# Transformer block over 16 NCHW images (channel attention, then a depthwise-conv FFN): the look-ahead section of the image and band loop

A Trainium2 kernel in Tile, reviewed for correctness before it was run.

## The reference

~~~python
import numpy as np
import jax
import jax.numpy as jnp
def _softmax(x, axis=-1):
    return jax.nn.softmax(x, axis=axis)
def _gelu(x):
    return jax.nn.gelu(x, approximate=True)
def _silu(x):
    return jax.nn.silu(x)
def _sigmoid(x):
    return jax.nn.sigmoid(x)
def _layernorm(x, axis=-1, eps=1e-5):
    m = jnp.mean(x, axis=axis, keepdims=True)
    v = jnp.var(x, axis=axis, keepdims=True)
    return (x - m) / jnp.sqrt(v + eps)
def _scatter_add(tgt, idx, src, axis=0):
    return tgt.at[idx].add(src)
def _segment_sum(src, seg, n):
    return jax.ops.segment_sum(src, seg, n)
kernel_name = 'mk_conv_seq_d1_conv_nchw128_649724'
def setup_inputs(seed: int = 0):
    np.random.seed(seed)
    _w = jnp.asarray
    def _rec_inputs():
        import jax
        import jax.numpy as jnp
        _gk = jax.random.key(seed)
        x = -0.0003482 + 1 * jax.random.normal(jax.random.fold_in(_gk, 1), (16, 128, 96, 96), jnp.float32)
        return x
    x = _rec_inputs()
    def _L0_conv_setup():
        import jax, jax.numpy as jnp
        import numpy as np
        from jax import lax
        B, C, H, W = (16, 128, 96, 96)
        HEADS = 8
        HEAD_DIM = C // HEADS
        HID = 4 * C
        EPS = 1e-05
        def _layernorm(x, w, b):
            mu = jnp.mean(x, axis=-1, keepdims=True)
            var = jnp.mean(jnp.square(x - mu), axis=-1, keepdims=True)
            return (x - mu) / jnp.sqrt(var + EPS) * w + b
        def _l2norm(x):
            n = jnp.sqrt(jnp.sum(jnp.square(x), axis=-1, keepdims=True))
            return x / jnp.maximum(n, 1e-12)
        def _attention(xn, wq, wk, wv, wp):
            b, h, w, c = xn.shape
            q = xn @ wq.T
            k = xn @ wk.T
            v = xn @ wv.T
            def split(t):
                return t.reshape(b, h * w, HEADS, HEAD_DIM).transpose(0, 2, 3, 1)
            q, k, v = (split(q), split(k), split(v))
            q = _l2norm(q)
            k = _l2norm(k)
            scale = HEAD_DIM ** (-0.5)
            attn = jnp.einsum('bhcn,bhdn->bhcd', q, k) * scale
            attn = jax.nn.softmax(attn, axis=-1)
            out = jnp.einsum('bhcd,bhdn->bhcn', attn, v)
            out = out.transpose(0, 3, 1, 2).reshape(b, h, w, c)
            return out @ wp.T
        def _ffn(xn_nchw, w_in, w_dw, w_out):
            h1 = jnp.einsum('bchw,oc->bohw', xn_nchw, w_in[:, :, 0, 0])
            h2 = lax.conv_general_dilated(h1, w_dw, window_strides=(1, 1), padding=((1, 1), (1, 1)), dimension_numbers=('NCHW', 'OIHW', 'NCHW'), feature_group_count=HID)
            h3 = jax.nn.gelu(h2, approximate=False)
            return jnp.einsum('bchw,oc->bohw', h3, w_out[:, :, 0, 0])
        key = jax.random.key(seed)
        ks = jax.random.split(key, 12)
        def lin(k, o, i):
            return (jax.random.normal(k, (o, i), jnp.float32) / np.sqrt(i)).astype(jnp.float32)
        return {'x': jax.random.normal(ks[0], (B, C, H, W), jnp.float32), 'ln1_w': jnp.ones((C,), jnp.float32), 'ln1_b': jnp.zeros((C,), jnp.float32), 'wq': lin(ks[1], C, C), 'wk': lin(ks[2], C, C), 'wv': lin(ks[3], C, C), 'wp': lin(ks[4], C, C), 'ln2_w': jnp.ones((C,), jnp.float32), 'ln2_b': jnp.zeros((C,), jnp.float32), 'w_in': (jax.random.normal(ks[5], (HID, C, 1, 1), jnp.float32) / np.sqrt(C)).astype(jnp.float32), 'w_dw': (jax.random.normal(ks[6], (HID, 1, 3, 3), jnp.float32) / 3.0).astype(jnp.float32), 'w_out': (jax.random.normal(ks[7], (C, HID, 1, 1), jnp.float32) / np.sqrt(HID)).astype(jnp.float32)}
    _L0_conv_all = _L0_conv_setup()
    _L0_conv_in = {k: v for k, v in _L0_conv_all.items() if k in ('ln1_w', 'ln1_b', 'wq', 'wk', 'wv', 'wp', 'ln2_w', 'ln2_b', 'w_in', 'w_dw', 'w_out', )}
    del _L0_conv_all
    return {
        "x": x,
        "L0_conv_ln1_w": _L0_conv_in["ln1_w"],
        "L0_conv_ln1_b": _L0_conv_in["ln1_b"],
        "L0_conv_wq": _L0_conv_in["wq"],
        "L0_conv_wk": _L0_conv_in["wk"],
        "L0_conv_wv": _L0_conv_in["wv"],
        "L0_conv_wp": _L0_conv_in["wp"],
        "L0_conv_ln2_w": _L0_conv_in["ln2_w"],
        "L0_conv_ln2_b": _L0_conv_in["ln2_b"],
        "L0_conv_w_in": _L0_conv_in["w_in"],
        "L0_conv_w_dw": _L0_conv_in["w_dw"],
        "L0_conv_w_out": _L0_conv_in["w_out"],
    }
def reference(x, L0_conv_ln1_w, L0_conv_ln1_b, L0_conv_wq, L0_conv_wk, L0_conv_wv, L0_conv_wp, L0_conv_ln2_w, L0_conv_ln2_b, L0_conv_w_in, L0_conv_w_dw, L0_conv_w_out):
    import jax
    import jax.numpy as jnp
    def _L0_conv_ref(x, ln1_w, ln1_b, wq, wk, wv, wp, ln2_w, ln2_b, w_in, w_dw, w_out):
        import jax, jax.numpy as jnp
        import numpy as np
        from jax import lax
        B, C, H, W = (16, 128, 96, 96)
        HEADS = 8
        HEAD_DIM = C // HEADS
        HID = 4 * C
        EPS = 1e-05
        def _layernorm(x, w, b):
            mu = jnp.mean(x, axis=-1, keepdims=True)
            var = jnp.mean(jnp.square(x - mu), axis=-1, keepdims=True)
            return (x - mu) / jnp.sqrt(var + EPS) * w + b
        def _l2norm(x):
            n = jnp.sqrt(jnp.sum(jnp.square(x), axis=-1, keepdims=True))
            return x / jnp.maximum(n, 1e-12)
        def _attention(xn, wq, wk, wv, wp):
            b, h, w, c = xn.shape
            q = xn @ wq.T
            k = xn @ wk.T
            v = xn @ wv.T
            def split(t):
                return t.reshape(b, h * w, HEADS, HEAD_DIM).transpose(0, 2, 3, 1)
            q, k, v = (split(q), split(k), split(v))
            q = _l2norm(q)
            k = _l2norm(k)
            scale = HEAD_DIM ** (-0.5)
            attn = jnp.einsum('bhcn,bhdn->bhcd', q, k) * scale
            attn = jax.nn.softmax(attn, axis=-1)
            out = jnp.einsum('bhcd,bhdn->bhcn', attn, v)
            out = out.transpose(0, 3, 1, 2).reshape(b, h, w, c)
            return out @ wp.T
        def _ffn(xn_nchw, w_in, w_dw, w_out):
            h1 = jnp.einsum('bchw,oc->bohw', xn_nchw, w_in[:, :, 0, 0])
            h2 = lax.conv_general_dilated(h1, w_dw, window_strides=(1, 1), padding=((1, 1), (1, 1)), dimension_numbers=('NCHW', 'OIHW', 'NCHW'), feature_group_count=HID)
            h3 = jax.nn.gelu(h2, approximate=False)
            return jnp.einsum('bchw,oc->bohw', h3, w_out[:, :, 0, 0])
        x_hwc = x.transpose(0, 2, 3, 1)
        xn1 = _layernorm(x_hwc, ln1_w, ln1_b)
        attn_out = _attention(xn1, wq, wk, wv, wp)
        x = x + attn_out.transpose(0, 3, 1, 2)
        x_hwc = x.transpose(0, 2, 3, 1)
        xn2 = _layernorm(x_hwc, ln2_w, ln2_b).transpose(0, 3, 1, 2)
        x = x + _ffn(xn2, w_in, w_dw, w_out)
        return x
    def _gn(v, G=32, eps=1e-5):
        B_, C_, H_, W_ = v.shape
        g = v.reshape(B_, G, C_ // G, H_, W_)
        m = jnp.mean(g, axis=(2, 3, 4), keepdims=True)
        s = jnp.var(g, axis=(2, 3, 4), keepdims=True)
        return ((g - m) / jnp.sqrt(s + eps)).reshape(v.shape)
    def _ln_c(v, eps=1e-6):
        m = jnp.mean(v, axis=1, keepdims=True)
        s = jnp.var(v, axis=1, keepdims=True)
        return (v - m) / jnp.sqrt(s + eps)
    def _ln_t(v, eps=1e-5):
        m = jnp.mean(v, axis=-1, keepdims=True)
        s = jnp.var(v, axis=-1, keepdims=True)
        return (v - m) / jnp.sqrt(s + eps)
    def _to_tokens(v):
        B_, C_, H_, W_ = v.shape
        return v.reshape(B_, C_, H_ * W_).transpose(0, 2, 1)
    def _from_tokens(t, like):
        B_, C_, H_, W_ = like.shape
        return t.transpose(0, 2, 1).reshape(B_, C_, H_, W_)
    x = _L0_conv_ref(x, L0_conv_ln1_w, L0_conv_ln1_b, L0_conv_wq, L0_conv_wk, L0_conv_wv, L0_conv_wp, L0_conv_ln2_w, L0_conv_ln2_b, L0_conv_w_in, L0_conv_w_dw, L0_conv_w_out)
    return x
~~~

## The kernel before

This version gave wrong values:

~~~text
output 0 (16, 128, 96, 96): relative error 2.167e+00 (under 2e-2 is asked for); farthest at (7, 28, 92, 64): 13.673600196838379 for 0.7020483016967773
~~~

~~~python
from contextlib import ExitStack
import concourse.bass as bass
import concourse.tile as tile
from concourse import mybir
from concourse.masks import make_block_diagonal, make_identity
from concourse._compat import with_exitstack
F32 = mybir.dt.float32
AF = mybir.ActivationFunctionType
ALU = mybir.AluOpType
AX = mybir.AxisListType
PSUM = bass.MemoryType.PSUM
HEADS = 8
EPS = 1e-5
UR = 4
BR = 12
PE_CHUNK = 3
@with_exitstack
def tile_restormer_block(
    ctx: ExitStack,
    tc: tile.TileContext,
    x: bass.AP,
    ln1_w: bass.AP,
    ln1_b: bass.AP,
    wq: bass.AP,
    wk: bass.AP,
    wv: bass.AP,
    wp: bass.AP,
    ln2_w: bass.AP,
    ln2_b: bass.AP,
    w_in: bass.AP,
    w_dw: bass.AP,
    w_out: bass.AP,
    out: bass.AP,
):
    nc = tc.nc
    B, C, H, W = x.shape
    P = 128
    HID = w_in.shape[0]
    NCH = HID // P
    NB, NU, UPB = H // BR, H // UR, BR // UR
    UT = UR * W
    TPU = UT // P
    NTOK = H * W
    HP, WP = H + 2, W + 2
    D = C // HEADS
    assert C == P and UT % P == 0 and H % BR == 0 and NCH == 4
    xv = x.rearrange("b c h w -> b c (h w)")
    ov = out.rearrange("b c h w -> b c (h w)")
    const = ctx.enter_context(tc.tile_pool(name="const", bufs=1))
    xpool = ctx.enter_context(tc.tile_pool(name="xpool", bufs=NB + 5))
    p_tr = ctx.enter_context(tc.tile_pool(name="p_tr", bufs=2, space=PSUM))
    p_h = ctx.enter_context(tc.tile_pool(name="p_h", bufs=3, space=PSUM))
    p_o = ctx.enter_context(tc.tile_pool(name="p_o", bufs=2, space=PSUM))
    p_g = ctx.enter_context(tc.tile_pool(name="p_g", bufs=1, space=PSUM))
    xbs = {}
    def load_band(i, b):
        t = xpool.tile([P, BR * W], F32, tag="xb", name=f"xb_{i}_{b}")
        nc.sync.dma_start(out=t, in_=xv[i, :, b * BR * W : (b + 1) * BR * W])
        xbs[i, b] = t
    ident = const.tile([P, P], F32, name="ident")
    make_identity(nc, ident)
    blocks = const.tile([P, P], F32, name="blocks")
    make_block_diagonal(nc, blocks, D)
    ones = const.tile([P, 1], F32, name="ones")
    nc.gpsimd.memset(ones, 1.0)
    mhalf = const.tile([P, 4], F32, name="mhalf")
    nc.gpsimd.memset(mhalf, -0.5)
    def column(v, name):
        t = const.tile([P, 1], F32, name=name)
        nc.scalar.dma_start(out=t, in_=v.rearrange("(c o) -> c o", o=1))
        return t
    w1, b1 = column(ln1_w, "w1"), column(ln1_b, "b1")
    w2, b2 = column(ln2_w, "w2"), column(ln2_b, "b2")
    wv_sb = const.tile([P, P], F32, name="wv_sb")
    nc.scalar.dma_start(out=wv_sb, in_=wv)
    dw = const.tile([P, NCH, 9], F32, name="dw")
    nc.scalar.dma_start(out=dw, in_=w_dw.rearrange("(n p) o kh kw -> p n (o kh kw)", p=P))
    wqkT = const.tile([P, 2 * P], F32, name="wqkT")
    cqk = const.tile([1, 2 * P], F32, name="cqk")
    wpT = const.tile([P, P], F32, name="wpT")
    winT = const.tile([P, NCH - 1, P], F32, name="winT")
    woutT = const.tile([P, NCH, P], F32, name="woutT")
    comp = const.tile([P, 9, P], F32, name="comp")
    for b in range(NB):
        load_band(0, b)
    with tc.tile_pool(name="setup", bufs=1) as sp, tc.tile_pool(name="setup2", bufs=2) as sp2:
        wqk_sb = sp.tile([P, 2, P], F32, name="wqk_sb")
        nc.scalar.dma_start(out=wqk_sb[:, 0, :], in_=wq)
        nc.scalar.dma_start(out=wqk_sb[:, 1, :], in_=wk)
        wp_sb = sp.tile([P, P], F32, name="wp_sb")
        nc.scalar.dma_start(out=wp_sb, in_=wp)
        win_sb = sp.tile([P, NCH, P], F32, name="win_sb")
        nc.scalar.dma_start(out=win_sb, in_=w_in.rearrange("(n p) c kh kw -> p n (c kh kw)", p=P))
        wout_sb = sp.tile([P, HID], F32, name="wout_sb")
        nc.scalar.dma_start(out=wout_sb, in_=w_out.rearrange("c j kh kw -> c (j kh kw)"))
        def transposed(dst, src):
            pt = p_tr.tile([P, P], F32, tag="tr", name="pt")
            nc.tensor.transpose(pt, src, ident)
            nc.vector.tensor_copy(dst, pt)
        wqkT0 = sp.tile([P, 2 * P], F32, name="wqkT0")
        for z in range(2):
            transposed(wqkT0[:, z * P : (z + 1) * P], wqk_sb[:, z, :])
        nc.vector.tensor_scalar(wqkT, wqkT0, w1, None, ALU.mult)
        pc = p_tr.tile([1, 2 * P], F32, tag="tr", name="pc")
        nc.tensor.matmul(pc, lhsT=b1, rhs=wqkT0, start=True, stop=True)
        nc.vector.tensor_copy(cqk, pc)
        transposed(wpT, wp_sb)
        for n in range(NCH):
            if n != PE_CHUNK:
                transposed(winT[:, n, :], win_sb[:, n, :])
            transposed(woutT[:, n, :], wout_sb[:, n * P : (n + 1) * P])
        for t in range(9):
            wt = sp2.tile([P, P], F32, tag="wt", name="wt")
            nc.vector.tensor_scalar(
                wt, win_sb[:, PE_CHUNK, :], dw[:, PE_CHUNK, t : t + 1], None, ALU.mult
            )
            transposed(comp[:, t, :], wt)
    pad = ctx.enter_context(tc.tile_pool(name="pad", bufs=1))
    xns = [pad.tile([P, HP, WP], F32, tag=f"xn{k}", name=f"xn{k}") for k in range(min(B, 2))]
    for xn in xns:
        nc.gpsimd.memset(xn[:, 0, :], 0.0)
        nc.gpsimd.memset(xn[:, HP - 1, :], 0.0)
        nc.gpsimd.memset(xn[:, 1 : HP - 1, 0:1], 0.0)
        nc.gpsimd.memset(xn[:, 1 : HP - 1, WP - 1 : WP], 0.0)
    small = ctx.enter_context(tc.tile_pool(name="small", bufs=4))
    xhp = ctx.enter_context(tc.tile_pool(name="xhp", bufs=3))
    att = ctx.enter_context(tc.tile_pool(name="att", bufs=1))
    keep = ctx.enter_context(tc.tile_pool(name="keep", bufs=2))
    h1p = ctx.enter_context(tc.tile_pool(name="h1p", bufs=2))
    h3p = ctx.enter_context(tc.tile_pool(name="h3p", bufs=2 * NCH))
    def interior(i, u):
        return xns[i % 2][:, 1 + u * UR : 1 + (u + 1) * UR, 1 : 1 + W]
    def rows(t):
        return t.rearrange("p (r w) -> p r w", w=W)
    def x_unit(i, u):
        b, s = divmod(u, UPB)
        return xbs[i, b][:, s * UT : (s + 1) * UT]
    def normalised(xt, name):
        pT = p_tr.tile([P, TPU, P], F32, tag="tr", name=f"pT_{name}")
        for j in range(TPU):
            nc.tensor.transpose(pT[:, j, :], xt[:, j * P : (j + 1) * P], ident)
        st = small.tile([P, TPU, 6], F32, tag="st", name=f"st_{name}")
        mv = small.tile([P, TPU, 2], F32, tag="mv", name=f"mv_{name}")
        for j in range(TPU):
            nc.vector.bn_stats(st[:, j, :], pT[:, j, :])
            nc.vector.bn_aggr(mv[:, j, :], st[:, j, :])
        ve = small.tile([P, TPU], F32, tag="ve", name=f"ve_{name}")
        nc.vector.tensor_scalar(ve, mv[:, :, 1], EPS, None, ALU.add)
        rstd = small.tile([P, TPU], F32, tag="rstd", name=f"rstd_{name}")
        nc.gpsimd.tensor_tensor(rstd, ve, mhalf[:, :TPU], ALU.pow)
        nb = small.tile([P, TPU], F32, tag="nb", name=f"nb_{name}")
        nc.vector.scalar_tensor_tensor(nb, mv[:, :, 0], -1.0, rstd, ALU.mult, ALU.mult)
        zT = xhp.tile([P, TPU, P], F32, tag="zT", name=f"zT_{name}")
        for j in range(TPU):
            nc.scalar.activation(
                zT[:, j, :], pT[:, j, :], AF.Identity,
                bias=nb[:, j : j + 1], scale=rstd[:, j : j + 1],
            )
        pB = p_tr.tile([P, UT], F32, tag="tr", name=f"pB_{name}")
        for j in range(TPU):
            nc.tensor.transpose(pB[:, j * P : (j + 1) * P], zT[:, j, :], ident)
        return zT, pB
    grams, sums, mats = {}, {}, {}
    def ln1_unit(i, u):
        if u == 0:
            grams[i] = p_g.tile([P, P], F32, tag="g", name=f"g_{i}")
            sums[i] = keep.tile([P, NU], F32, tag="sums", name=f"sums_{i}")
        zT, pB = normalised(x_unit(i, u), f"a{i}_{u}")
        for j in range(TPU):
            nc.tensor.matmul(
                grams[i], lhsT=zT[:, j, :], rhs=zT[:, j, :],
                start=(u == 0 and j == 0), stop=(u == NU - 1 and j == TPU - 1),
            )
        nc.scalar.activation(
            interior(i, u), rows(pB), AF.Identity, accum_out=sums[i][:, u : u + 1]
        )
    def attention(i):
        def sb(shape, tag, pool=att):
            return pool.tile(shape, F32, tag=tag, name=f"{tag}_{i}")
        def ps(shape, tag):
            return p_tr.tile(shape, F32, tag="tr", name=f"{tag}_{i}")
        s = sb([P, 1], "s")
        nc.vector.tensor_reduce(s, sums[i], AX.X, ALU.add)
        g = sb([P, P], "gsb")
        nc.vector.tensor_copy(g, grams[i])
        ps_s = ps([1, P], "ps_s")
        nc.tensor.matmul(ps_s, lhsT=s, rhs=ident, start=True, stop=True)
        srow = sb([1, P], "srow")
        nc.vector.tensor_copy(srow, ps_s)
        ps_u = ps([P, 2 * P], "ps_u")
        nc.tensor.matmul(ps_u, lhsT=g, rhs=wqkT, start=True, stop=False)
        nc.tensor.matmul(ps_u, lhsT=srow, rhs=cqk, start=False, stop=True)
        u = sb([P, 2 * P], "u")
        nc.vector.tensor_copy(u, ps_u)
        ps_r = ps([1, 2 * P], "ps_r")
        nc.tensor.matmul(ps_r, lhsT=s, rhs=wqkT, start=True, stop=True)
        srqk = sb([1, 2 * P], "srqk")
        nc.vector.scalar_tensor_tensor(srqk, cqk, float(NTOK), ps_r, ALU.mult, ALU.add)
        prod = sb([P, 2 * P], "prod")
        nc.vector.tensor_mul(prod, u, wqkT)
        prow = sb([1, 2 * P], "prow")
        nc.vector.tensor_mul(prow, srqk, cqk)
        ps_n = ps([P, 2], "ps_n")
        for z in range(2):
            zs = slice(z * P, (z + 1) * P)
            nc.tensor.matmul(ps_n[:, z : z + 1], lhsT=prod[:, zs], rhs=ones, start=True, stop=False)
            nc.tensor.matmul(
                ps_n[:, z : z + 1], lhsT=prow[:, zs], rhs=ones[0:1, :], start=False, stop=True
            )
        n2 = sb([P, 2], "n2")
        nc.vector.tensor_scalar(n2, ps_n, 1e-24, None, ALU.max)
        rn = sb([P, 2], "rn")
        nc.gpsimd.tensor_tensor(rn, n2, mhalf[:, :2], ALU.pow)
        rq = sb([P, 1], "rq")
        nc.vector.tensor_scalar(rq, rn[:, 0:1], float(D) ** -0.5, None, ALU.mult)
        ps_kq = ps([P, P], "ps_kq")
        nc.tensor.matmul(ps_kq, lhsT=u[:, P:], rhs=wqkT[:, :P], start=True, stop=False)
        nc.tensor.matmul(ps_kq, lhsT=srqk[:, P:], rhs=cqk[:, :P], start=False, stop=True)
        kq = sb([P, P], "kq")
        nc.vector.tensor_scalar(kq, ps_kq, rn[:, 1:2], None, ALU.mult)
        ps_qk = ps([P, P], "ps_qk")
        nc.tensor.transpose(ps_qk, kq, ident)
        e = sb([P, P], "e")
        nc.scalar.activation(e, ps_qk, AF.Exp, scale=rq)
        em = sb([P, P], "em")
        nc.vector.tensor_mul(em, e, blocks)
        den = sb([P, 1], "den")
        nc.vector.tensor_reduce(den, em, AX.X, ALU.add)
        rden = sb([P, 1], "rden")
        nc.vector.reciprocal(rden, den)
        a = sb([P, P], "a")
        nc.vector.tensor_scalar(a, em, rden, None, ALU.mult)
        ps_y = ps([P, P], "ps_y")
        nc.tensor.matmul(ps_y, lhsT=a, rhs=wpT, start=True, stop=True)
        y = sb([P, P], "y")
        nc.vector.tensor_copy(y, ps_y)
        ps_m = ps([P, P], "ps_m")
        nc.tensor.matmul(ps_m, lhsT=wv_sb, rhs=y, start=True, stop=True)
        mT = sb([P, P], "mT")
        nc.vector.tensor_copy(mT, ps_m)
        mwT = sb([P, P], "mwT", keep)
        nc.vector.tensor_scalar(mwT, ps_m, w1, None, ALU.mult)
        ps_d = ps([P, 1], "ps_d")
        nc.tensor.matmul(ps_d, lhsT=mT, rhs=b1, start=True, stop=True)
        d = sb([P, 1], "d", keep)
        nc.vector.tensor_copy(d, ps_d)
        mats[i] = mwT, d
    def ln2_unit(i, u):
        mwT, d = mats[i]
        pm = p_h.tile([P, UT], F32, tag="h", name=f"pm_{i}_{u}")
        nc.tensor.matmul(rows(pm), lhsT=mwT, rhs=interior(i, u), start=True, stop=True)
        xt = x_unit(i, u)
        nc.vector.scalar_tensor_tensor(xt, pm, d, xt, ALU.add, ALU.add)
        _, pB = normalised(xt, f"b{i}_{u}")
        nc.scalar.activation(interior(i, u), rows(pB), AF.Identity, bias=b2, scale=w2)
    def by_taps(i, b, n, h3):
        xn, r0 = xns[i % 2], b * BR
        h1 = h1p.tile([P, BR + 2, WP], F32, tag="h1", name=f"h1_{i}_{b}_{n}")
        for r in range(0, BR + 2, 5):
            k = min(5, BR + 2 - r)
            ph = p_h.tile([P, k, WP], F32, tag="h", name=f"ph_{i}_{b}_{n}_{r}")
            nc.tensor.matmul(
                ph, lhsT=winT[:, n, :], rhs=xn[:, r0 + r : r0 + r + k, :], start=True, stop=True
            )
            nc.scalar.copy(h1[:, r : r + k, :], ph)
        nc.scalar.activation(h3, h1[:, 0:BR, 0:W], AF.Copy, scale=dw[:, n, 0:1])
        for t in range(1, 9):
            dy, dx = divmod(t, 3)
            nc.vector.scalar_tensor_tensor(
                h3, h1[:, dy : dy + BR, dx : dx + W], dw[:, n, t : t + 1], h3, ALU.mult, ALU.add
            )
        nc.scalar.activation(h3, h3, AF.Gelu)
    def by_matmuls(i, b, s, h3):
        xn = xns[i % 2]
        pc = p_h.tile([P, UR, W], F32, tag="h", name=f"pc_{i}_{b}_{s}")
        for t in range(9):
            dy, dx = divmod(t, 3)
            r = b * BR + s * UR + dy
            nc.tensor.matmul(
                pc, lhsT=comp[:, t, :], rhs=xn[:, r : r + UR, dx : dx + W],
                start=(t == 0), stop=(t == 8),
            )
        nc.scalar.activation(h3[:, s * UR : (s + 1) * UR, :], pc, AF.Gelu)
    def ffn_out(i, b, s, hs):
        po = p_o.tile([P, UT], F32, tag="o", name=f"po_{i}_{b}_{s}")
        order = [PE_CHUNK] + [n for n in range(NCH) if n != PE_CHUNK]
        for k, n in enumerate(order):
            nc.tensor.matmul(
                rows(po), lhsT=woutT[:, n, :], rhs=hs[n][:, s * UR : (s + 1) * UR, :],
                start=(k == 0), stop=(k == NCH - 1),
            )
        xt = x_unit(i, s + b * UPB)
        nc.vector.tensor_add(xt, po, xt)
        if s == UPB - 1:
            nc.sync.dma_start(out=ov[i, :, b * BR * W : (b + 1) * BR * W], in_=xbs[i, b])
    def ffn_band(i, b):
        hs = [
            h3p.tile([P, BR, W], F32, tag="h3", name=f"h3_{i}_{b}_{n}") for n in range(NCH)
        ]
        taps = [n for n in range(NCH) if n != PE_CHUNK]
        hidden = []
        for k in range(UPB):
            hidden.append(lambda n=taps[k]: by_taps(i, b, n, hs[n]))
            hidden.append(lambda k=k: by_matmuls(i, b, k, hs[PE_CHUNK]))
        return hidden, [lambda s=s: ffn_out(i, b, s, hs) for s in range(UPB)]
    for u in range(NU):
        ln1_unit(0, u)
    attention(0)
    for u in range(2 * UPB):
        ln2_unit(0, u)
    ahead = NU // (NB - 2)
    loaded = {i: 0 for i in range(1, B)}
    def load_until(i, n):
        while i < B and loaded[i] < min(n, NB):
            load_band(i, loaded[i])
            loaded[i] += 1
    load_until(1, 2)
    outs = []
    for i in range(B):
        for b in range(NB):
            beside = []
            if i + 1 < B:
                load_until(i + 1, -(-(b + 2) * ahead // UPB))
                for u in range(b * ahead, min(NU, (b + 1) * ahead)):
                    beside.append(lambda u=u: ln1_unit(i + 1, u))
                if b == NB - 2:
                    beside.append(lambda: attention(i + 1))
            i2, b2 = (i, b + 2) if b + 2 < NB else (i + 1, b + 2 - NB)
            if i2 < B:
                for u in range(b2 * UPB, (b2 + 1) * UPB):
                    beside.append(lambda u=u, i2=i2: ln2_unit(i2, u))
            hidden, next_outs = ffn_band(i, b)
            steps = hidden + outs
            outs = next_outs
            done = 0
            for k, step in enumerate(steps):
                step()
                until = -(-(k + 1) * len(beside) // len(steps))
                while done < until:
                    beside[done]()
                    done += 1
        load_until(i + 2, 2)
    for step in outs:
        step()
_INS = ['x', 'L0_conv_ln1_w', 'L0_conv_ln1_b', 'L0_conv_wq', 'L0_conv_wk', 'L0_conv_wv', 'L0_conv_wp',
        'L0_conv_ln2_w', 'L0_conv_ln2_b', 'L0_conv_w_in', 'L0_conv_w_dw', 'L0_conv_w_out']
def kernel(**inputs):
    import numpy as _np
    import concourse.bacc as _bacc
    import concourse.tile as _tile
    from concourse import mybir as _mybir
    from concourse.bass_utils import run_bass_kernel_spmd as _run
    nc = _bacc.Bacc("TRN2", target_bir_lowering=False, num_devices=1)
    arrays, args = {}, []
    for name in _INS:
        a = _np.ascontiguousarray(inputs[name])
        arrays[f"in_{name}_dram"] = a
        args.append(nc.dram_tensor(f"in_{name}_dram", a.shape, _mybir.dt.from_np(a.dtype), kind="ExternalInput").ap())
    args.append(nc.dram_tensor("out_0_dram", inputs["x"].shape, _mybir.dt.float32, kind="ExternalOutput").ap())
    with _tile.TileContext(nc) as tc:
        tile_restormer_block(tc, *args)
    r = _run(nc, [arrays], core_ids=[0])
    return r.results[0]["out_0_dram"]
~~~

## The change

The kernel pipelines images band by band. While the FFN of one band runs, the loop interleaves first-norm units of the next image, that image's attention, and second-norm units two bands ahead. The edit gives the look-ahead image and band indices names of their own, `ni` and `nb`, so that they stay apart from the parameter columns `w1, b1, w2, b2` that the nested helpers read. Each queued `ln2_unit` call binds its unit and image through lambda defaults.

~~~diff
--- before.py
+++ after.py
@@ -324,12 +324,12 @@
                 for u in range(b * ahead, min(NU, (b + 1) * ahead)):
                     beside.append(lambda u=u: ln1_unit(i + 1, u))
                 if b == NB - 2:
                     beside.append(lambda: attention(i + 1))
-            i2, b2 = (i, b + 2) if b + 2 < NB else (i + 1, b + 2 - NB)
-            if i2 < B:
-                for u in range(b2 * UPB, (b2 + 1) * UPB):
-                    beside.append(lambda u=u, i2=i2: ln2_unit(i2, u))
+            ni, nb = (i, b + 2) if b + 2 < NB else (i + 1, b + 2 - NB)
+            if ni < B:
+                for u in range(nb * UPB, (nb + 1) * UPB):
+                    beside.append(lambda u=u, ni=ni: ln2_unit(ni, u))
             hidden, next_outs = ffn_band(i, b)
             steps = hidden + outs
             outs = next_outs
             done = 0
~~~

## The check

The check is the build for the chip, then a run in the instruction-level simulator with its race detector on. The run must end, and the outputs must be finite and agree with the reference within bounds. The ways it can end:

A. it passes
B. a data race: two accesses to the same memory (SBUF, PSUM or DRAM) that nothing orders, a PSUM bank conflict among them
C. a semaphore race: a wait that different increments can meet, or an increment or clear that is not ordered with a wait and can change what the wait sees
D. deadlock or hang: instructions wait on each other for ever, whether the build finds the cycle, the simulator stops, or the run times out
E. NaN or inf turns up in an output or on the way
F. wrong values: finite, but they differ from the reference by more than the check allows
G. a read of memory that was never written or still holds another tile's data, or an access out of bounds
H. the build refuses the kernel: no space, an operand or instruction that the hardware rules do not allow, or a check of the builder such as low-precision accumulation
I. the chip stops the program with an error

## The review, before the run

**What the edit changes.** `ln2_unit` is nested and reads `b2` from the enclosing function in `bias=b2, scale=w2`. The old loop assigned an integer to the same `b2`. After the six warm-up units, every second norm therefore received a band number as its bias.

The old error fits this. Band 7 got bias 7, and the worst point, row 92, lies in band 7 (rows 84 to 95). The mean of b² over bands 0 to 7 is 17.5. About half of that survives GELU, which gives an output error near 3 against a reference spread near 1.2 to 1.4. The ratio is near the reported 2.167, so no second fault is needed to explain it.

**Do the new names collide?** `normalised` has `nb = small.tile(...)`, but that assignment makes it local there. No nested function reads `ni` or `nb` freely. The other loop names in the outer scope (`i`, `b`, `u`, `k`, `t`, `n`, `done`, `until`) are parameters or locals in every helper. `lambda u=u: ln1_unit(i + 1, u)` and `lambda: attention(i + 1)` do read `i` freely, but they run inside the same trip. `outs` crosses trips, and its `i, b, hs` belong to its own `ffn_band` call.

**Trip counts.** NB=8, NU=24, UPB=3, ahead=4.
- First-norm units 0 to 23 of the next image finish at b=5. Attention comes at b=6, before `ln2_unit(i+1, 0..2)` in the same list. Units 3 to 5 follow at b=7.
- Band b then needs second-norm rows through the first row of band b+1, which were written one trip earlier. The units written during band b touch only band b+2.

**`xns` buffers.** Image i+1 writes `xns[(i+1) % 2]`. Its last readers, the convolutions of image i-1, are traced earlier, and the delayed `outs` do not read `xns`. The borders are zeroed once and `interior` never covers them. The input convolution has no bias, so zero padding is exact. Row reads end at 84+14=98=HP.

**`xpool`.** At trip b the live bands are those of image i from b-1 onward, plus min(8, ceil(4(b+2)/3)) of the next image. This gives 12 at b=0 and b=1, 13 at b=2, 3 and 4, and fewer later. There are 13 slots.

**Other pools.** `h3p` has 8 slots for two bands of 4, and `outs` of band b is traced before band b+2 first writes. `keep` holds two images. `grams[i]` is copied in `attention(i)` before `ln1_unit(i+1, 0)` starts the next group in the single `p_g` slot. `b2` is a `const` tile written by one DMA; Tile orders that write before its readers, and the warm-up units already used this form.

**PSUM.** 2+3+2+1 is 8 banks. The largest tile is 5·98=490 fp32, under 512. In `ps_n` the second column's start clears the bank's written-bits. The Trainium skill ("PSUM — Partial Sum Buffer") says that this leaves data intact, and the first column's group is already closed.

**Algebra.** `u` is G·W plus s·c, and `srqk` is N·c plus s·W, so the norms and `ps_kq` expand correctly with b1. `kq` is scaled by k norms per row. After the transpose, `scale=rq` scales q rows, and `blocks` masks heads of 16. `ps_y` and `ps_m` give (wp·A·wv)ᵀ, and `mwT` applies w1 on the input channel. The second norm computes w2·z+b2, matching the func(scale·in+bias) form in the Trainium skill ("ScalarE: Activation LUTs"). `comp` folds tap weights into the input rows before transposing. Tap order and offsets match the padded convolution.

**Numerics.** Everything is fp32. The power is taken of var+1e-5, or of n2 clamped at 1e-24, and exponents stay near ±0.25. With ln1_b zero, the `accum_out` sums reach only terms multiplied by zero, so these inputs barely test them.

**Build and ordering.** Shapes, pools and queues are those of the version that already built and ran to the end. The only difference is the bias operand.

**Least trusted:** the old large error could have hidden a small one, in the Gelu table or the bn_stats variance. Neither shows a cause by reading.

A 93%, B 1%, C 0.5%, D 1%, E 0.5%, F 3%, G 0.5%, H 0.4%, I 0.1%

Forecast: A

## The result

The version passed the check.

## Why

The earlier run decides most of this. The version before had the same pools, shapes, queues and matmuls. It built, ran to the end and gave finite values with relative error 2.167. The diff only renames two loop variables, and the renamed version passes, so the rebinding was the cause.

**The name.** `w2, b2 = column(ln2_w, "w2"), column(ln2_b, "b2")` binds a tile in the outer function. `ln2_unit` takes no such parameter, so `bias=b2, scale=w2` looks the name up when the unit is called. The old line `i2, b2 = (i, b + 2) if b + 2 < NB else (i + 1, b + 2 - NB)` rebound it to an integer. The six warm-up calls ran before the loop and still saw the tile. Every later call saw the band being normalised.

`ln2_b` is all zeros, so the error in the bias equals the band number: none for band 0 and 7 for band 7. The reported worst point, row 92, lies in band 7 (rows 84 to 95).

**Why the new names are safe.** `ni` is read only in the loop and in a lambda default. The helper `normalised` assigns its own `nb`, which is therefore local to it. If that helper had read an outer `nb`, the rename would have moved the fault. Dropping `u=u` from the lambda would matter too: `u` would then be read after its loop had ended, so every queued `ln2_unit` call in the list would take the last unit. Dropping `ni=ni` would not, because the list is drained within the trip, while `ni` still has the same value.

**Look-ahead distance.** Trip b convolves rows up to the first row of band b+1, while the queued calls normalise band b+2. That first row was finished one trip earlier, or in the warm-up for the first trip of image 0. With a distance of one band, some convolutions would be traced before the second norm of the row they read; the accesses would be ordered, and the values wrong.

**Image order.** With `ahead` = 4, the first-norm units of the next image end at b=5. `attention(i + 1)` is queued at b=6, ahead of the `ln2_unit` calls that read `mats[i + 1]`. The convolutions of image i use `xns[i % 2]`, and the next image's first norm fills the other buffer.

**Slots.** `xpool` has 13. At b=2, bands 1 to 7 of one image and six of the next are live, which is exactly 13; b=3 and b=4 also give 13. One slot fewer would make a load wait for a store that is traced later. `h3p` holds two bands of four, which the delayed `outs` need.

**Gram bank.** The sum runs over 24 units of three matmuls with one `start`. `p_g` has a single slot, so no other group's `start` clears its written-bits.

**Not settled.** `ln2_b` is zero and `ln2_w` is one, so a constant zero bias would pass as well; nonzero biases were not run. The same holds for every term with `b1`. How far below 2e-2 the error now lies is not shown.

## On a chip

The pass does not show that the chip's Gelu, Exp and GpSimd power give results as close as the simulator's; the Trainium skill ("ScalarE: Activation LUTs") says that activation functions are fitted tables with an error budget for each function. Speed and behaviour on a chip were not run.

## The review in hindsight

The forecast was right. The deciding step was to see that `ln2_unit` reads `b2` from the enclosing function, and then to test that against the old failure: band 7 with bias 7, row 92 inside band 7, and an estimated size near the reported 2.167. This left no need for a second fault. The check of `nb` against the local in `normalised` closed the one new collision that the rename could have brought.

Two limits remain. The size estimate is rough ("About half of that survives GELU"), so it supports the cause without excluding a small second error, as the review's last paragraph admits. The review also notes that zero `ln1_b` leaves its terms almost untested, but does not say the same of the changed line. `ln2_b` comes from `jnp.zeros((C,), jnp.float32)`, so the pass shows that the band number is gone, not that the bias column is applied correctly.

## What to carry to other kernels

In a kernel built from nested Python helpers, list the outer names that each helper reads freely and look for any later assignment to them, loop variables and tuple targets included. A tile name rebound to a number can still build and run, as here, and give finite wrong values. When such a name is changed, check the new one against every helper as well. Look at the test inputs too: a zero bias or unit scale can hide errors in the very operand that was repaired.
